# A change to a kernel

A Trainium2 kernel in Tile. Each change is traced through the code before it is run; then its result is given, and at the end why.

## The inputs

From the reference program:

~~~python
kernel_name = 'mk_adaln_d1_jaxref_r4_9b2dc8'
~~~

The reference program's inputs, by name, type and shape:

~~~text
L0_attn_x: float32 [4, 512, 512]
L0_attn_ln1_g: float32 [512]
L0_attn_ln1_b: float32 [512]
L0_attn_ln2_g: float32 [512]
L0_attn_ln2_b: float32 [512]
L0_attn_tm_decay: float32 [512]
L0_attn_tm_first: float32 [512]
L0_attn_tm_mk: float32 [1, 1, 512]
L0_attn_tm_mv: float32 [1, 1, 512]
L0_attn_tm_mr: float32 [1, 1, 512]
L0_attn_Wk: float32 [512, 512]
L0_attn_Wv: float32 [512, 512]
L0_attn_Wr: float32 [512, 512]
L0_attn_Wo: float32 [512, 512]
L0_attn_cm_mk: float32 [1, 1, 512]
L0_attn_cm_mr: float32 [1, 1, 512]
L0_attn_Wkey: float32 [2048, 512]
L0_attn_Wval: float32 [512, 2048]
L0_attn_Wcr: float32 [512, 512]
L0_ffn_Wsh_up: float32 [2, 512, 256]
L0_ffn_Wsh_down: float32 [2, 256, 512]
L0_ffn_Wrt_up: float32 [16, 512, 256]
L0_ffn_Wrt_down: float32 [16, 256, 512]
L0_ffn_W_router: float32 [512, 16]
L0_c: float32 [4, 512]
L0_wmod: float32 [512, 3072]
~~~

## The kernel

This version passes the check below.

~~~python
from contextlib import ExitStack
import concourse.bass as bass
import concourse.tile as tile
from concourse import mybir
from concourse.masks import make_identity
from concourse._compat import with_exitstack
F32 = mybir.dt.float32
I32 = mybir.dt.int32
AF = mybir.ActivationFunctionType
ALU = mybir.AluOpType
AX = mybir.AxisListType
P = 128
B, T, H = 4, 512, 512
NT = T // P
NK = H // P
FF = 4 * H
NF = FF // P
NG = FF // H
D = 256
ND = D // P
E_SH, E_RT = 2, 16
TOP = 2
N = B * T
NTT = B * NT
N_SLOT = (TOP * N - E_RT) // P + E_RT
ROWS = N_SLOT * P
EPS = 1e-5
N_ROW_TILES = 65
AHEAD = 3
NEG = -1e38
(LN1_G, LN1_B, LN2_G, LN2_B, FIRST, MK, MV, MR, CK, CR) = range(10)
(SA, CA, GA, SB, CB, GB) = range(6)
@with_exitstack
def adaln_block(
    ctx: ExitStack,
    tc: tile.TileContext,
    x: bass.AP,
    c_t: bass.AP,
    w_mod: bass.AP,
    vecs: bass.AP,
    wk_t: bass.AP,
    wv_t: bass.AP,
    wr_t: bass.AP,
    wo_t: bass.AP,
    wkey_t: bass.AP,
    wval_t: bass.AP,
    wcr_t: bass.AP,
    sh_up: bass.AP,
    sh_down: bass.AP,
    rt_up: bass.AP,
    rt_down: bass.AP,
    w_router: bass.AP,
    out: bass.AP,
):
    tc_guard = tc.manual_schedule(engines={getattr(mybir.EngineType, e) for e in ("PE", "DVE", "Activation", "Pool", "SP")})
    ctx.enter_context(tc_guard)
    nc = tc.nc
    SMALL = dict(allow_small_or_imprecise_dtypes=True)
    const = ctx.enter_context(tc.tile_pool(name="const", bufs=1))
    wpool = ctx.enter_context(tc.tile_pool(name="w", bufs=8))
    tpool = ctx.enter_context(tc.tile_pool(name="t", bufs=N_ROW_TILES))
    stat = ctx.enter_context(tc.tile_pool(name="stat", bufs=8))
    dram = ctx.enter_context(tc.tile_pool(name="dram", bufs=1, space=bass.MemoryType.DRAM))
    psum = ctx.enter_context(tc.tile_pool(name="psum", bufs=4, space=bass.MemoryType.PSUM))
    def bank(name, tag="ps"):
        return psum.tile([P, 512], F32, tag=tag, name=name)
    def row_tile(name, shape=(P, H)):
        return tpool.tile(list(shape), F32, tag="t", name=name)
    def w_tile(name):
        return wpool.tile([P, NK, H], F32, tag="w", name=name)
    def load_w(src, name, parts=1):
        w = w_tile(name)
        n = NK // parts
        rows = src.rearrange("(k p) o -> p k o", p=P)
        for i in range(parts):
            nc.sync.dma_start(w[:, i * n : (i + 1) * n, :], rows[:, i * n : (i + 1) * n, :])
        return w
    def load_mod(i, parts=1):
        return load_w(w_mod[:, i * H : (i + 1) * H], f"wmod_{i}", parts)
    def load_x(b, t, name):
        xt = row_tile(name)
        nc.sync.dma_start(xt, x[b, t * P : (t + 1) * P, :])
        return xt
    cs = const.tile([P, NK, B], F32, tag="cs", name="cs")
    nc.sync.dma_start(cs, c_t)
    vec = const.tile([P, 10, NK], F32, tag="vec", name="vec")
    nc.sync.dma_start(vec, vecs)
    x1s = [None] * B
    x1s[0] = [load_x(0, t, f"x_0_{t}") for t in range(NT)]
    wm = {CA: load_mod(CA, parts=4), SA: load_mod(SA, parts=4)}
    wk, wv = load_w(wk_t, "wk"), load_w(wv_t, "wv")
    x1s[1] = [load_x(1, t, f"x_1_{t}") for t in range(NT)]
    wr, wo = load_w(wr_t, "wr"), load_w(wo_t, "wo")
    ident = const.tile([P, P], F32, tag="ident", name="ident")
    make_identity(nc, ident)
    minus_half = const.tile([P, 1], F32, tag="mhalf", name="minus_half")
    nc.gpsimd.memset(minus_half, -0.5)
    neg = const.tile([P, 1], F32, tag="neg", name="neg")
    nc.gpsimd.memset(neg, NEG)
    ones = const.tile([P, H], F32, tag="ones", name="ones")
    nc.gpsimd.memset(ones, 1.0)
    csig = const.tile([P, NK, B], F32, tag="csig", name="csig")
    nc.scalar.activation(csig, cs, AF.Sigmoid)
    nc.vector.tensor_mul(cs, cs, csig)
    mod_d = dram.tile([6, B, H], F32, tag="mod", name="mod_d")
    def mod_products(rows):
        ps = bank(f"ps_mod_{rows[0]}", "acc")
        for k in range(NK):
            for j, i in enumerate(rows):
                nc.tensor.matmul(
                    ps[32 * j : 32 * j + B, :],
                    cs[:, k, :],
                    wm[i][:, k, :],
                    start=(k == 0),
                    stop=(k == NK - 1),
                    tile_position=(0, 32 * j),
                )
        return ps
    def mod_rows(rows, ps):
        row = row_tile(f"row_{rows[0]}")
        for j, i in enumerate(rows):
            at = slice(32 * j, 32 * j + B)
            if i in (CA, CB):
                nc.scalar.activation(row[at, :], ps[at, :], AF.Identity, bias=ones[at, 0:1])
            elif i in (SA, SB):
                nc.scalar.activation(row[at, :], ps[at, :], AF.Copy)
            else:
                mag = row_tile(f"mag_{i}")
                nc.scalar.activation(mag[at, :], ps[at, :], AF.Abs)
                nc.gpsimd.tensor_scalar(mag[at, :], mag[at, :], 0.25, None, ALU.max)
                nc.vector.tensor_scalar(row[at, :], ps[at, :], 0.0, 2.0, ALU.is_ge, ALU.mult)
                nc.vector.scalar_tensor_tensor(row[at, :], row[at, :], -1.0, mag[at, :], ALU.add, ALU.mult)
            nc.sync.dma_start(mod_d[i], row[at, :])
    def spread(i, b):
        t = row_tile(f"mod_{i}_{b}")
        nc.sync.dma_start(t, mod_d[i, b : b + 1, :].broadcast_to([P, H]))
        return t
    def spread_first(i):
        ps = bank(f"ps_first_{i}", "ps")
        if i == CA:
            nc.tensor.matmul(ps, ones[0:1, :P], ones[0:1, :], start=True, stop=False)
        for k in range(NK):
            nc.tensor.matmul(
                ps, cs[:, k, 0:1].broadcast_to([P, P]), wm[i][:, k, :], start=(k == 0 and i != CA), stop=(k == NK - 1)
            )
        return ps
    def statistics(src, name):
        st = stat.tile([P, 6], F32, tag="st", name=f"st_{name}")
        nc.vector.bn_stats(st, src)
        mv = stat.tile([P, 2], F32, tag="mv", name=f"mv_{name}")
        nc.vector.bn_aggr(mv, st)
        rstd = stat.tile([P, 1], F32, tag="rstd", name=f"rstd_{name}")
        nc.vector.tensor_scalar(rstd, mv[:, 1:2], EPS, None, ALU.add)
        nc.gpsimd.tensor_tensor(rstd, rstd, minus_half, ALU.pow)
        return mv, rstd
    def modulated(dst, src, s, gain, bias):
        mv, rstd = s
        nc.vector.scalar_tensor_tensor(dst, src, mv[:, 0:1], gain, ALU.subtract, ALU.mult)
        nc.vector.scalar_tensor_tensor(dst, dst, rstd, bias, ALU.mult, ALU.add)
    def shift_of(s, name):
        mv, rstd = s
        nm = stat.tile([P, 1], F32, tag="nm", name=f"nm_{name}")
        nc.vector.scalar_tensor_tensor(nm, mv[:, 0:1], -1.0, rstd, ALU.mult, ALU.mult)
        return nm
    def normed(src, s, name):
        mv, rstd = s
        nm = shift_of(s, name)
        n = row_tile(f"xn_{name}")
        nc.scalar.activation(n, src, AF.Identity, scale=rstd, bias=nm)
        return n
    def turned(xn, k, name, tag):
        ps = bank(f"ps_t_{name}_{k}", tag)
        for t in range(NT):
            nc.tensor.transpose(ps[:, t * P : (t + 1) * P], xn[t][:, k * P : (k + 1) * P], ident)
        return ps
    def affine(ps, k, gain, bias, name):
        hT = row_tile(f"hT_{name}_{k}", (P, T))
        nc.scalar.activation(hT, ps, AF.Identity, scale=vec[:, gain, k : k + 1], bias=vec[:, bias, k : k + 1])
        return hT
    def mixed(hT, k, m, name):
        t = row_tile(f"mix_{name}_{m}_{k}", (P, T))
        nc.scalar.activation(t, hT, AF.Copy, scale=vec[:, m, k : k + 1])
        if m == MR:
            u = row_tile(f"shift_{name}_{m}_{k}", (P, T))
            nc.scalar.activation(u, hT, AF.Copy, scale=inv[:, m - MK, k : k + 1])
            nc.gpsimd.tensor_add(t[:, 1:], t[:, 1:], u[:, : T - 1])
        else:
            nc.vector.scalar_tensor_tensor(
                t[:, 1:], hT[:, : T - 1], inv[:, m - MK, k : k + 1], t[:, 1:], ALU.mult, ALU.add
            )
        return t
    time_mixes, channel_mixes = [None] * B, [None] * B
    spreads = {}
    def time_loads(b):
        if x1s[b] is None:
            x1s[b] = [load_x(b, t, f"x_{b}_{t}") for t in range(NT)]
        spreads[b] = spread(CA, b), spread(SA, b)
    def mix_steps(xn, gain, bias, mixes, out, name, tag):
        ps = turned(xn, 0, name, tag)
        yield
        for k in range(NK):
            hT = affine(ps, k, gain, bias, name)
            for m in mixes:
                out[m].append(mixed(hT, k, m, name))
            if k + 1 < NK:
                ps = turned(xn, k + 1, name, tag)
            yield
    def time_front(b):
        xt = x1s[b]
        ca, sa = spreads.pop(b)
        s0, s1, xn = {}, {}, {}
        def a(t):
            s0[t] = statistics(xt[t], f"ln0_{b}_{t}")
        def m(t):
            modulated(xt[t], xt[t], s0[t], ca, sa)
            s1[t] = statistics(xt[t], f"ln1_{b}_{t}")
        def n(t):
            xn[t] = normed(xt[t], s1[t], f"ln1_{b}_{t}")
        a(0), a(1)
        yield
        m(0)
        yield
        m(1), n(0)
        yield
        a(2), a(3), n(1)
        yield
        m(2)
        yield
        m(3), n(2)
        yield
        n(3)
        yield
        yield
        time_mixes[b] = {i: [] for i in (MK, MV, MR)}
        yield from mix_steps(xn, LN1_G, LN1_B, (MK, MV, MR), time_mixes[b], f"ln1_{b}", "acc")
    def channel_front(b, tag):
        xt = x1s[b]
        s, xn = {}, {}
        for t in range(NT):
            s[t] = statistics(xt[t], f"ln2_{b}_{t}")
            if t >= 1:
                xn[t - 1] = normed(xt[t - 1], s[t - 1], f"ln2_{b}_{t - 1}")
            yield
        xn[NT - 1] = normed(xt[NT - 1], s[NT - 1], f"ln2_{b}_{NT - 1}")
        yield
        yield
        channel_mixes[b] = {i: [] for i in (CK, CR)}
        yield from mix_steps(xn, LN2_G, LN2_B, (CK, CR), channel_mixes[b], f"ln2_{b}", tag)
    def project(w, acts, m, ps):
        for k in range(NK):
            nc.tensor.matmul(ps, w[:, k, m * P : (m + 1) * P], acts[k], start=(k == 0), stop=(k == NK - 1))
    def project_tokens(w, acts, t, ps):
        for k in range(NK):
            nc.tensor.matmul(ps, acts[k][:, t * P : (t + 1) * P], w[:, k, :], start=(k == 0), stop=(k == NK - 1))
    rws = [None] * B
    pend = []
    def flush():
        while pend:
            pend.pop(0)()
    def exponents(b, m, ps_k):
        first = vec[:, FIRST, m : m + 1]
        p, e1, e2 = (row_tile(f"{n}_{b}_{m}", (P, T)) for n in ("p", "e1", "e2"))
        nc.vector.tensor_scalar(p, ps_k, first, NEG, ALU.add, ALU.max)
        nc.vector.scalar_tensor_tensor(e2, ps_k, first, p, ALU.add, ALU.subtract)
        nc.scalar.activation(e2, e2, AF.Exp)
        nc.scalar.activation(e1, p, AF.Exp, scale=-1.0, bias=neg)
        nc.scalar.activation(e1, e1, AF.Copy, scale=0.0)
        return p, e1, e2
    def fraction(b, m, ps_v, p, e1, e2):
        av = row_tile(f"av_{b}_{m}", (P, T))
        nc.gpsimd.tensor_add(p, e1, e2)
        nc.vector.tensor_mul(av, e2, ps_v)
        nc.gpsimd.tensor_add(av, av, e1)
        return p, av
    def gated(b, m, ps_r, p, e2):
        er = row_tile(f"er_{b}_{m}", (P, T))
        nc.scalar.activation(er, ps_r, AF.Exp, scale=-1.0)
        def divide():
            nc.vector.scalar_tensor_tensor(p, er, 1.0, p, ALU.add, ALU.mult)
            nc.vector.reciprocal(p, p)
            nc.gpsimd.tensor_mul(e2, e2, p)
        pend.append(divide)
        rws[b].append(e2)
    def k_step(b, m):
        ps = bank(f"ps_k_{b}_{m}")
        project(wk, time_mixes[b][MK], m, ps)
        yield
        out = exponents(b, m, ps)
        flush()
        return out
    def v_step(b, m, st, tag="ps"):
        ps = bank(f"ps_v_{b}_{m}", tag)
        project(wv, time_mixes[b][MV], m, ps)
        yield
        out = fraction(b, m, ps, *st)
        flush()
        return out
    def r_step(b, m, st):
        ps = bank(f"ps_r_{b}_{m}")
        project(wr, time_mixes[b][MR], m, ps)
        yield
        gated(b, m, ps, *st)
    def o_steps(b):
        flush()
        for t in range(NT):
            ps = bank(f"ps_o_{b}_{t}", "acc")
            project_tokens(wo, rws[b], t, ps)
            yield
            nc.vector.tensor_add(x1s[b][t], x1s[b][t], ps)
        rws[b] = None
    def time_first():
        b = 0
        rws[b] = []
        xt = x1s[b]
        s0 = [statistics(xt[t], f"ln0_{b}_{t}") for t in range(NT)]
        ca = spread_first(CA)
        for t in range(NT):
            nc.vector.scalar_tensor_tensor(xt[t], xt[t], s0[t][0][:, 0:1], ca, ALU.subtract, ALU.mult)
        sa = spread_first(SA)
        s1, xn = {}, {}
        for t in range(NT):
            nc.vector.scalar_tensor_tensor(xt[t], xt[t], s0[t][1], sa, ALU.mult, ALU.add)
            s1[t] = statistics(xt[t], f"ln1_{b}_{t}")
            if t >= 1:
                xn[t - 1] = normed(xt[t - 1], s1[t - 1], f"ln1_{b}_{t - 1}")
        xn[NT - 1] = normed(xt[NT - 1], s1[NT - 1], f"ln1_{b}_{NT - 1}")
        mod_rows((CA, SA), mod_products((CA, SA)))
        time_loads(1)
        wm[GA], wm[CB] = load_mod(GA), load_mod(CB)
        turns = [turned(xn, k, f"ln1_{b}", "acc") for k in range(NK)]
        hTs = []
        mx = time_mixes[b] = {i: [] for i in (MK, MV, MR)}
        kps = [bank(f"ps_k_{b}_{m}") for m in range(NK)]
        for k in range(NK):
            hTs.append(affine(turns[k], k, LN1_G, LN1_B, f"ln1_{b}"))
            mx[MK].append(mixed(hTs[k], k, MK, f"ln1_{b}"))
            for m in range(NK):
                nc.tensor.matmul(
                    kps[m], wk[:, k, m * P : (m + 1) * P], mx[MK][k], start=(k == 0), stop=(k == NK - 1)
                )
        for m in (MV, MR):
            for k in range(NK):
                mx[m].append(mixed(hTs[k], k, m, f"ln1_{b}"))
        yield
        sts = [exponents(b, m, kps[m]) for m in range(2)]
        for m in range(NK):
            st = yield from v_step(b, m, sts[m], "acc")
            if m + 2 < NK:
                sts.append(exponents(b, m + 2, kps[m + 2]))
            yield from r_step(b, m, st)
            if m == 0:
                wm[SB], wm[GB] = load_mod(SB), load_mod(GB)
        time_mixes[b] = None
        rows = (GA, CB, SB, GB)
        ps = mod_products(rows)
        yield
        flush()
        mod_rows(rows, ps)
        yield from o_steps(b)
    def time_mix(b):
        rws[b] = []
        if b + 1 < B:
            time_loads(b + 1)
        for m in range(NK):
            st = yield from k_step(b, m)
            st = yield from v_step(b, m, st)
            yield from r_step(b, m, st)
            if m == 0 and b > 1:
                yield from o_steps(b - 1)
        time_mixes[b] = None
    h3_d = dram.tile([N, H], F32, tag="h3_d", name="h3_d")
    h3s = [None] * B
    wkey, wval = {}, {}
    def load_ff(b, g):
        wkey[b, g] = load_w(wkey_t[:, g * H : (g + 1) * H], f"wkey_{b}_{g}")
        wval[b, g] = load_w(wval_t[g * H : (g + 1) * H, :], f"wval_{b}_{g}")
    def channel_mix(b):
        xk, xr = channel_mixes[b][CK], channel_mixes[b][CR]
        x1, ga = x1s[b], spread(GA, b)
        srs, xres = [], []
        for t in range(NT):
            ps = bank(f"ps_cr_{b}_{t}")
            project_tokens(wcr, xr, t, ps)
            yield
            sr = row_tile(f"sr_{b}_{t}")
            nc.scalar.activation(sr, ps, AF.Sigmoid)
            nc.gpsimd.tensor_mul(sr, sr, ga)
            srs.append(sr)
            if b == 0 and t == 1:
                yield from o_steps(B - 1)
            if t == 0:
                xres = [load_x(b, i, f"xr_{b}_{i}") for i in range(NT)]
            else:
                nc.gpsimd.tensor_mul(x1[t - 1], x1[t - 1], ga)
                nc.gpsimd.tensor_add(x1[t - 1], x1[t - 1], xres[t - 1])
        nc.gpsimd.tensor_mul(x1[NT - 1], x1[NT - 1], ga)
        nc.gpsimd.tensor_add(x1[NT - 1], x1[NT - 1], xres[NT - 1])
        kv = [bank(f"ps_kv_{b}_{t}", "acc") for t in range(NT)]
        def value(f, s):
            w = wval[b, f // NK]
            for t in range(NT):
                nc.tensor.matmul(
                    kv[t], s[:, t * P : (t + 1) * P], w[:, f % NK, :], start=(f == 0), stop=(f == NF - 1)
                )
        held = None
        for f in range(NF):
            ps = bank(f"ps_kk_{b}_{f}")
            project(wkey[b, f // NK], xk, f % NK, ps)
            yield
            s = row_tile(f"s_{b}_{f}", (P, T))
            nc.scalar.activation(s, ps, AF.Sigmoid)
            nc.vector.tensor_mul(s, s, ps)
            if held is not None:
                value(*held)
                yield
            held = (f, s)
            if f % NK == 1:
                g = f // NK + 1
                if g < NG:
                    load_ff(b, g)
                elif b + 1 < B:
                    load_ff(b + 1, 0)
        value(*held)
        yield
        for t in range(NT):
            nc.vector.tensor_mul(srs[t], srs[t], kv[t])
            nc.vector.tensor_add(x1[t], x1[t], srs[t])
        channel_mixes[b] = None
    gates = const.tile([P, TOP, NTT], F32, tag="gates", name="gates")
    picks = [const.tile([P, NTT, E_RT], F32, tag=f"pick_{i}", name=f"pick_{i}") for i in range(TOP)]
    sums = const.tile([P, NTT + 1, E_RT], F32, tag="sums", name="sums")
    slot_of = const.tile([P, TOP, NTT], F32, tag="slot_of", name="slot_of")
    row_of = const.tile([P, TOP, NTT], F32, tag="row_of", name="row_of")
    def channel_back(b):
        cb, sb = spread(CB, b), spread(SB, b)
        xt = x1s[b]
        s, xn = {}, {}
        def m(t):
            xn[t] = row_tile(f"h3r_{b}_{t}")
            modulated(xn[t], xt[t], s[t], cb, sb)
        def store(t):
            nc.sync.dma_start(h3_d[(b * NT + t) * P : (b * NT + t + 1) * P, :], xn[t])
        for t in range(NT):
            s[t] = statistics(xt[t], f"ln3_{b}_{t}")
            yield
            if t >= 1:
                m(t - 1)
                yield
            if t >= 2:
                store(t - 2)
        m(NT - 1)
        yield
        store(NT - 2), store(NT - 1)
        if b == B - 1:
            for earlier in range(b):
                rows_of(earlier)
        h3s[b] = []
        ps = turned(xn, 0, f"ln3_{b}", "ps")
        yield
        for k in range(NK):
            h = row_tile(f"h3_{b}_{k}", (P, T))
            nc.scalar.activation(h, ps, AF.Copy)
            h3s[b].append(h)
            if k + 1 < NK:
                ps = turned(xn, k + 1, f"ln3_{b}", "ps")
            yield
        ps = bank(f"ps_l_{b}")
        for k in range(NK):
            nc.tensor.matmul(
                ps[32 * k : 32 * (k + 1), :], router[:, k, :], h3s[b][k], start=True, stop=True, tile_position=(0, 32 * k)
            )
        yield
        lT = row_tile(f"lT_{b}", (P, T))
        nc.scalar.activation(lT, ps, AF.Copy)
        yield
        ps_l = bank(f"ps_lt_{b}")
        for t in range(NT):
            nc.tensor.transpose(ps_l[:, t * P : (t + 1) * P], lT[:, t * P : (t + 1) * P], ident)
        yield
        wide = [P, NT, E_RT]
        tiles = slice(b * NT, (b + 1) * NT)
        def small(name, n=NT, dtype=F32):
            return stat.tile([P, n], dtype, tag=name, name=f"{name}_{b}", bufs=1)
        def table(name):
            return stat.tile(wide, F32, tag=name, name=f"{name}_{b}", bufs=1)
        def over(t):
            return t[:, :, None].broadcast_to(wide)
        logits = table("logits")
        nc.vector.tensor_reduce(
            logits,
            ps_l.rearrange("p (t k e) -> p t k e", t=NT, k=NK)[:, :, :, :E_RT].rearrange("p t k e -> p t e k"),
            AX.X,
            ALU.add,
        )
        red, total, probs = small("red"), small("total"), table("probs")
        nc.vector.tensor_reduce(red, logits, AX.X, ALU.max)
        nc.vector.tensor_tensor(probs, logits, over(red), ALU.subtract)
        nc.scalar.activation(probs, probs, AF.Exp)
        yield
        nc.vector.tensor_reduce(total, probs, AX.X, ALU.add)
        nc.vector.reciprocal(total, total)
        nc.vector.tensor_tensor(probs, probs, over(total), ALU.mult)
        for i in range(TOP):
            top, pick = gates[:, i, tiles], picks[i][:, tiles, :]
            nc.vector.tensor_reduce(top, probs, AX.X, ALU.max)
            nc.vector.tensor_tensor(pick, probs, over(top), ALU.is_equal)
            nc.vector.tensor_tensor(pick, pick, order[:, None, :].broadcast_to(wide), ALU.mult)
            rank = small("rank")
            nc.vector.tensor_reduce(rank, pick, AX.X, ALU.max)
            nc.vector.tensor_tensor(pick, pick, over(rank), ALU.is_equal)
            if i == 0:
                nc.vector.scalar_tensor_tensor(probs, pick, -2.0, probs, ALU.mult, ALU.add)
                yield
        both = table("both")
        nc.vector.tensor_add(both, picks[0][:, tiles, :], picks[1][:, tiles, :])
        yield
        ps_n = bank(f"ps_n_{b}")
        W = NT * E_RT
        for j, mat in enumerate((ahead, ones[:, :P])):
            nc.tensor.matmul(ps_n[:, j * W : (j + 1) * W], mat, both.rearrange("p t e -> p (t e)"), start=True, stop=True)
        yield
        for t in range(NT):
            n = b * NT + t
            nc.vector.tensor_add(sums[:, n + 1, :], sums[:, n, :], ps_n[:, W + t * E_RT : W + (t + 1) * E_RT])
        place = table("place")
        nc.vector.tensor_tensor(
            place, sums[:, tiles, :], ps_n[:, :W].rearrange("p (t e) -> p t e", e=E_RT), ALU.add
        )
        pos = stat.tile([P, TOP, NT], F32, tag="pos", name=f"pos_{b}", bufs=1)
        for i in range(TOP):
            nc.vector.tensor_tensor(probs, picks[i][:, tiles, :], place, ALU.mult)
            nc.vector.tensor_reduce(pos[:, i, :], probs, AX.X, ALU.add)
        pos_i = stat.tile([P, TOP, NT], I32, tag="pos_i", name=f"pos_i_{b}", bufs=1)
        part = stat.tile([P, TOP, NT], I32, tag="part", name=f"part_{b}", bufs=1)
        nc.vector.tensor_copy(pos_i, pos)
        nc.vector.tensor_scalar(part, pos_i, 7, None, ALU.arith_shift_right)
        nc.vector.tensor_copy(slot_of[:, :, tiles], part)
        nc.vector.tensor_scalar(pos_i, pos_i, P - 1, None, ALU.bitwise_and)
        nc.vector.tensor_copy(row_of[:, :, tiles], pos_i)
        yield
    y_d = dram.tile([ROWS, H], F32, tag="y_d", name="y_d")
    def expert_tile(name):
        w = wpool.tile([P, NK * D + ND * H], F32, tag="w", name=name)
        wu = w[:, : NK * D].rearrange("p (k d) -> p k d", k=NK)
        wd = w[:, NK * D :].rearrange("p (k h) -> p k h", k=ND)
        return wu, wd
    def load_shared(e):
        wu, wd = expert_tile(f"wsh_{e}")
        nc.sync.dma_start(wu, sh_up[e].rearrange("(k p) d -> p k d", p=P))
        nc.sync.dma_start(wd, sh_down[e].rearrange("(k p) h -> p k h", p=P))
        return wu, wd
    plan = {}
    at_rows = {}
    def rows_of(b):
        for i in range(TOP):
            t = row_tile(f"at_row_{b}_{i}", (P, NT, P))
            shape = [P, NT, P]
            tiles = slice(b * NT, (b + 1) * NT)
            nc.vector.tensor_tensor(
                t, ramp[:, None, :].broadcast_to(shape), row_of[:, i, tiles, None].broadcast_to(shape), ALU.is_equal
            )
            nc.gpsimd.tensor_tensor(t, t, number[:, tiles, None].broadcast_to(shape), ALU.mult)
            at_rows[b, i] = t
    def dispatch():
        NC = TOP * NTT
        def small(name, n, dtype=F32, p=P):
            return const.tile([p, n], dtype, tag=name, name=name)
        rows_of(B - 1)
        table = row_tile("table", (P, E_RT, E_RT))
        nc.vector.tensor_tensor(
            table, sums[:, NTT, :, None].broadcast_to(square), fills[:, None, :].broadcast_to(square), ALU.is_gt
        )
        n_slots, ends, first = small("n_slots", E_RT), small("ends", E_RT), small("first", E_RT)
        nc.vector.tensor_reduce(n_slots, table, AX.X, ALU.add)
        nc.vector.tensor_tensor(table, upto, n_slots[:, None, :].broadcast_to(square), ALU.mult)
        nc.vector.tensor_reduce(ends, table, AX.X, ALU.add)
        nc.vector.tensor_sub(first, ends, n_slots)
        start = const.tile([P, TOP, NTT], F32, tag="start", name="start")
        for i in range(TOP):
            nc.vector.tensor_tensor(
                picks[i], picks[i], first[:, None, :].broadcast_to([P, NTT, E_RT]), ALU.mult
            )
            nc.vector.tensor_reduce(start[:, i, :], picks[i], AX.X, ALU.add)
        nc.vector.tensor_add(slot_of, slot_of, start)
        yield
        ps_rows = bank("ps_rows")
        for b in range(B):
            t = row_tile(f"at_slot_{b}", (P, TOP, NT, N_SLOT))
            tiles = slice(b * NT, (b + 1) * NT)
            for i in range(TOP):
                shape = [P, NT, N_SLOT]
                nc.vector.tensor_tensor(
                    t[:, i],
                    ramp[:, None, :N_SLOT].broadcast_to(shape),
                    slot_of[:, i, tiles, None].broadcast_to(shape),
                    ALU.is_equal,
                )
            if b:
                products(b - 1, held, ps_rows)
            held = t
            yield
        products(B - 1, held, ps_rows)
        behind = row_tile("behind", (1, N_SLOT // 2 + 1, E_RT))
        expert, expert_i = small("expert", N_SLOT, p=1), small("expert_i", N_SLOT, I32, p=1)
        for lo in (0, N_SLOT // 2 + 1):
            hi = min(lo + N_SLOT // 2 + 1, N_SLOT)
            shape = [1, hi - lo, E_RT]
            nc.vector.tensor_tensor(
                behind[:, : hi - lo],
                ends[0:1, None, :].broadcast_to(shape),
                ramp[0:1, lo:hi, None].broadcast_to(shape),
                ALU.is_le,
            )
            nc.vector.tensor_reduce(expert[:, lo:hi], behind[:, : hi - lo], AX.X, ALU.add)
        nc.vector.tensor_scalar(expert_i, expert, float(E_RT - 1), None, ALU.min)
        pos = small("pos_all", NC)
        nc.vector.scalar_tensor_tensor(
            pos,
            slot_of.rearrange("p i n -> p (i n)"),
            float(P),
            row_of.rearrange("p i n -> p (i n)"),
            ALU.mult,
            ALU.add,
        )
        pos_i = small("pos_all_i", NC, I32)
        nc.vector.tensor_copy(pos_i, pos)
        yield
        by_slot = row_tile("by_slot", (N_SLOT, P))
        nc.vector.tensor_copy(by_slot, ps_rows[:N_SLOT, :P])
        yield
        ps = bank("ps_token")
        nc.tensor.transpose(ps[:, :N_SLOT], by_slot, ident[:N_SLOT, :N_SLOT])
        token = small("token", N_SLOT, I32)
        nc.vector.tensor_copy(token, ps[:, :N_SLOT])
        plan.update(expert_i=expert_i, token=token, pos_i=pos_i)
        yield
    def products(b, at_slot, ps_rows):
        for i in range(TOP):
            for t in range(NT):
                nc.tensor.matmul(
                    ps_rows[:N_SLOT, :P],
                    at_slot[:, i, t, :],
                    at_rows[b, i][:, t, :],
                    start=(b == 0 and i == 0 and t == 0),
                    stop=(b == B - 1 and i == TOP - 1 and t == NT - 1),
                )
    def shared_experts(b):
        mid = []
        for wu, _ in shared:
            for m in range(ND):
                ps = bank(f"ps_up_sh_{b}_{len(mid)}")
                for k in range(NK):
                    nc.tensor.matmul(
                        ps, wu[:, k, m * P : (m + 1) * P], h3s[b][k], start=(k == 0), stop=(k == NK - 1)
                    )
                yield
                act = row_tile(f"mid_{b}_{len(mid)}", (P, T))
                nc.scalar.activation(act, ps, AF.Gelu)
                mid.append(act)
        h3s[b] = None
        for t in range(NT):
            ps = bank(f"ps_down_sh_{b}_{t}", "acc")
            for j, act in enumerate(mid):
                nc.tensor.matmul(
                    ps,
                    act[:, t * P : (t + 1) * P],
                    shared[j // ND][1][:, j % ND, :],
                    start=(j == 0),
                    stop=(j == len(mid) - 1),
                )
            yield
            add = row_tile(f"add_{b}_{t}")
            nc.vector.tensor_mul(add, ps, gbs[b])
            nc.vector.tensor_add(x1s[b][t], x1s[b][t], add)
            contribution(b, t)
    def fetch(s):
        xg = row_tile(f"xg_{s}")
        nc.gpsimd.indirect_dma_start(
            out=xg,
            out_offset=None,
            in_=h3_d,
            in_offset=bass.IndirectOffsetOnAxis(ap=plan["token"][:, s : s + 1], axis=0),
        )
        e = nc.sync.value_load(plan["expert_i"][0:1, s : s + 1], min_val=0, max_val=E_RT - 1)
        wu, wd = expert_tile(f"wrt_{s}")
        nc.sync.dma_start(wu, rt_up[bass.ds(e, 1)].rearrange("o (k p) d -> p (o k) d", p=P))
        nc.sync.dma_start(wd, rt_down[bass.ds(e, 1)].rearrange("o (k p) h -> p (o k) h", p=P))
        return xg, wu, wd
    def turn(s, xg, wu, wd):
        ps = bank(f"ps_xt_{s}")
        for k in range(NK):
            nc.tensor.transpose(ps[:, k * P : (k + 1) * P], xg[:, k * P : (k + 1) * P], ident)
        xt = row_tile(f"xt_{s}", (P, NK, P))
        nc.vector.tensor_copy(xt.rearrange("p k t -> p (k t)"), ps)
        return s, xt, wu, wd
    def up(s, xt, wu, wd):
        ps = bank(f"ps_up_{s}")
        for k in range(NK):
            nc.tensor.matmul(ps[:, :D], xt[:, k, :], wu[:, k, :], start=(k == 0), stop=(k == NK - 1))
        act = row_tile(f"act_{s}", (P, D))
        nc.scalar.activation(act, ps[:, :D], AF.Gelu)
        return s, act, wd
    def turn_mid(s, act, wd):
        ps = bank(f"ps_at_{s}", "acc")
        for j in range(ND):
            nc.tensor.transpose(ps[:, j * P : (j + 1) * P], act[:, j * P : (j + 1) * P], ident)
        at = row_tile(f"at_{s}", (P, ND, P))
        nc.vector.tensor_copy(at.rearrange("p k t -> p (k t)"), ps[:, : ND * P])
        return s, at, wd
    def down(s, at, wd):
        ps = bank(f"ps_down_{s}", "acc")
        for j in range(ND):
            nc.tensor.matmul(ps, at[:, j, :], wd[:, j, :], start=(j == 0), stop=(j == ND - 1))
        y = row_tile(f"y_{s}")
        nc.scalar.activation(y, ps, AF.Copy)
        return s, y
    def keep(s, y):
        nc.sync.dma_start(y_d[s * P : (s + 1) * P, :], y)
    def slots():
        steps = [turn, up, turn_mid, down, keep]
        flight = [None] * len(steps)
        ready = [fetch(s) for s in range(AHEAD)]
        for s in range(N_SLOT + len(steps) - 1):
            args = (s, *ready.pop(0)) if s < N_SLOT else None
            for i, step in enumerate(steps):
                done = step(*args) if args is not None else None
                args, flight[i] = flight[i], done
            if s + AHEAD < N_SLOT:
                ready.append(fetch(s + AHEAD))
    added = {}
    def contribution(b, t):
        added[b, t] = added.get((b, t), 0) + 1
        if added[b, t] == 2:
            nc.sync.dma_start(out[b, t * P : (t + 1) * P, :], x1s[b][t])
    def combine(b):
        def rows(t):
            n = b * NT + t
            ys = []
            for i in range(TOP):
                y = row_tile(f"y_{i}_{n}")
                c = i * NTT + n
                nc.gpsimd.indirect_dma_start(
                    out=y,
                    out_offset=None,
                    in_=y_d,
                    in_offset=bass.IndirectOffsetOnAxis(ap=plan["pos_i"][:, c : c + 1], axis=0),
                )
                ys.append(y)
            return ys
        got = [rows(t) for t in range(NT)]
        yield
        yield
        for t in range(NT):
            y0, y1 = got[t]
            n = b * NT + t
            nc.scalar.activation(y1, y1, AF.Copy, scale=gates[:, 1, n : n + 1])
            nc.vector.scalar_tensor_tensor(y0, y0, gates[:, 0, n : n + 1], y1, ALU.mult, ALU.add)
            nc.vector.tensor_mul(y0, y0, gbs[b])
            nc.vector.tensor_add(x1s[b][t], x1s[b][t], y0)
            yield
            contribution(b, t)
    def weave(main, back, per=1):
        for _ in main:
            for _ in range(per):
                next(back, None)
    def drain(back):
        for _ in back:
            pass
    def chained(*parts):
        for p in parts:
            yield from p()
    inv = const.tile([P, 5, NK], F32, tag="inv", name="inv")
    nc.vector.tensor_scalar(inv, vec[:, MK : CR + 1, :], -1.0, 1.0, ALU.mult, ALU.add)
    first = time_first()
    next(first)
    order = const.tile([P, E_RT], F32, tag="order", name="order")
    nc.gpsimd.iota(order, pattern=[[-1, E_RT]], base=E_RT, channel_multiplier=0, **SMALL)
    ramp = const.tile([P, P], F32, tag="ramp", name="ramp")
    nc.gpsimd.iota(ramp, pattern=[[1, P]], base=0, channel_multiplier=0, **SMALL)
    number = const.tile([P, NTT], F32, tag="number", name="number")
    nc.gpsimd.iota(number, pattern=[[P, NTT]], base=0, channel_multiplier=1, **SMALL)
    fills = const.tile([P, NTT], F32, tag="fills", name="fills")
    nc.gpsimd.iota(fills, pattern=[[P, NTT]], base=0, channel_multiplier=0, **SMALL)
    nc.gpsimd.memset(sums[:, 0, :], 0.0)
    ahead = const.tile([P, P], F32, tag="ahead", name="ahead")
    nc.gpsimd.affine_select(
        ahead, ones[:, :P], pattern=[[1, P]], base=0, channel_multiplier=-1, compare_op=ALU.is_gt, fill=0.0
    )
    square = [P, E_RT, E_RT]
    upto = const.tile(square, F32, tag="upto", name="upto")
    nc.gpsimd.affine_select(
        upto,
        ones[:, 0:1, None].broadcast_to(square),
        pattern=[[1, E_RT], [-1, E_RT]],
        base=0,
        channel_multiplier=0,
        compare_op=ALU.is_ge,
        fill=0.0,
    )
    router = const.tile([P, NK, 32], F32, tag="router", name="router")
    nc.gpsimd.memset(router, 0.0)
    back = time_front(1)
    next(back)
    weave(first, back)
    drain(back)
    nc.sync.dma_start(router[:, :, :E_RT], w_router.rearrange("(k p) e -> p k e", p=P))
    for b in range(1, B):
        if b + 1 < B:
            back = chained(lambda: time_front(b + 1))
        else:
            wcr = load_w(wcr_t, "wcr")
            load_ff(0, 0)
            back = channel_front(0, "acc")
        weave(time_mix(b), back)
        drain(back)
    for b in range(B):
        parts = []
        if b + 1 < B:
            parts.append(lambda: channel_front(b + 1, "ps"))
        if b >= 1:
            parts.append(lambda: channel_back(b - 1))
        back = chained(*parts)
        weave(channel_mix(b), back)
        drain(back)
    shared = [load_shared(e) for e in range(E_SH)]
    gbs = [spread(GB, b) for b in range(B)]
    back = chained(lambda: channel_back(B - 1), dispatch)
    for b in range(B // 2):
        weave(shared_experts(b), back, 2)
    drain(back)
    slots()
    back = chained(*[lambda b=b: combine(b) for b in (0, 1, 2, 3)])
    for b in range(B // 2, B):
        weave(shared_experts(b), back, 2)
    drain(back)
_VECS = ["ln1_g", "ln1_b", "ln2_g", "ln2_b", "tm_first", "tm_mk", "tm_mv", "tm_mr", "cm_mk", "cm_mr"]
def kernel(**inputs):
    import numpy as _np
    import concourse.bacc as _bacc
    import concourse.tile as _tile
    from concourse import mybir as _mybir
    from concourse.bass_utils import run_bass_kernel_spmd as _run
    a = {k: _np.asarray(v) for k, v in inputs.items()}
    vecs = _np.stack([a[f"L0_attn_{n}"].reshape(NK, P) for n in _VECS])
    laid = {
        "x": a["L0_attn_x"],
        "c_t": a["L0_c"].reshape(B, NK, P).transpose(2, 1, 0),
        "w_mod": a["L0_wmod"],
        "vecs": vecs.transpose(2, 0, 1),
        "wk_t": a["L0_attn_Wk"].T,
        "wv_t": a["L0_attn_Wv"].T,
        "wr_t": a["L0_attn_Wr"].T,
        "wo_t": a["L0_attn_Wo"].T,
        "wkey_t": a["L0_attn_Wkey"].T,
        "wval_t": a["L0_attn_Wval"].T,
        "wcr_t": a["L0_attn_Wcr"].T,
        "sh_up": a["L0_ffn_Wsh_up"],
        "sh_down": a["L0_ffn_Wsh_down"],
        "rt_up": a["L0_ffn_Wrt_up"],
        "rt_down": a["L0_ffn_Wrt_down"],
        "w_router": a["L0_ffn_W_router"],
    }
    nc = _bacc.Bacc("TRN2", target_bir_lowering=False, num_devices=1)
    arrays, args = {}, []
    for name, v in laid.items():
        v = _np.ascontiguousarray(v)
        arrays[f"in_{name}_dram"] = v
        dt = _mybir.dt.from_np(v.dtype)
        args.append(nc.dram_tensor(f"in_{name}_dram", v.shape, dt, kind="ExternalInput").ap())
    args.append(nc.dram_tensor("out_0_dram", (B, T, H), F32, kind="ExternalOutput").ap())
    with _tile.TileContext(nc) as tc:
        adaln_block(tc, *args)
    r = _run(nc, [arrays], core_ids=[0])
    return r.results[0]["out_0_dram"]
~~~

## The check

Each version is built for the chip and then run in the instruction-level simulator with its race detector on. The run must end, and the outputs must be finite and agree with the reference within bounds. A version can fail by a data race, a semaphore race, a deadlock, NaN or inf, wrong values, a read of memory that it has not written, or a refusal by the build. The simulator fills memory that was never written with NaN and refuses most reads of bytes that still belong to an earlier tile. Tile gives a tile its slot at its first write; tiles of one tag take their slots in the order in which the code first writes them, while other ready work may be reordered; a deadlock over slots is found when the kernel is built.

## Change 1, to the kernel above

~~~diff
--- before.py
+++ after.py
@@ -26,6 +26,7 @@
 ROWS = N_SLOT * P
 EPS = 1e-5
 N_ROW_TILES = 65
+N_FIRST = 41
 AHEAD = 3
 NEG = -1e38
 (LN1_G, LN1_B, LN2_G, LN2_B, FIRST, MK, MV, MR, CK, CR) = range(10)
@@ -150,7 +151,7 @@
         mv = stat.tile([P, 2], F32, tag="mv", name=f"mv_{name}")
         nc.vector.bn_aggr(mv, st)
         rstd = stat.tile([P, 1], F32, tag="rstd", name=f"rstd_{name}")
-        nc.vector.tensor_scalar(rstd, mv[:, 1:2], EPS, None, ALU.add)
+        nc.gpsimd.tensor_scalar(rstd, mv[:, 1:2], EPS, None, ALU.add)
         nc.gpsimd.tensor_tensor(rstd, rstd, minus_half, ALU.pow)
         return mv, rstd
     def modulated(dst, src, s, gain, bias):
@@ -160,7 +161,7 @@
     def shift_of(s, name):
         mv, rstd = s
         nm = stat.tile([P, 1], F32, tag="nm", name=f"nm_{name}")
-        nc.vector.scalar_tensor_tensor(nm, mv[:, 0:1], -1.0, rstd, ALU.mult, ALU.mult)
+        nc.gpsimd.tensor_scalar(nm, mv[:, 0:1], rstd, -1.0, ALU.mult, ALU.mult)
         return nm
     def normed(src, s, name):
         mv, rstd = s
@@ -253,10 +254,6 @@
         for k in range(NK):
             nc.tensor.matmul(ps, acts[k][:, t * P : (t + 1) * P], w[:, k, :], start=(k == 0), stop=(k == NK - 1))
     rws = [None] * B
-    pend = []
-    def flush():
-        while pend:
-            pend.pop(0)()
     def exponents(b, m, ps_k):
         first = vec[:, FIRST, m : m + 1]
         p, e1, e2 = (row_tile(f"{n}_{b}_{m}", (P, T)) for n in ("p", "e1", "e2"))
@@ -266,42 +263,35 @@
         nc.scalar.activation(e1, p, AF.Exp, scale=-1.0, bias=neg)
         nc.scalar.activation(e1, e1, AF.Copy, scale=0.0)
         return p, e1, e2
-    def fraction(b, m, ps_v, p, e1, e2):
+    def gated(b, m, ps_r, p, e1, e2):
+        er = row_tile(f"er_{b}_{m}", (P, T))
+        nc.gpsimd.tensor_add(p, e1, e2)
+        nc.scalar.activation(er, ps_r, AF.Exp, scale=-1.0)
+        return er
+    def fraction(b, m, ps_v, p, e1, e2, er):
         av = row_tile(f"av_{b}_{m}", (P, T))
-        nc.gpsimd.tensor_add(p, e1, e2)
+        nc.vector.scalar_tensor_tensor(p, er, 1.0, p, ALU.add, ALU.mult)
+        nc.vector.reciprocal(p, p)
         nc.vector.tensor_mul(av, e2, ps_v)
         nc.gpsimd.tensor_add(av, av, e1)
-        return p, av
-    def gated(b, m, ps_r, p, e2):
-        er = row_tile(f"er_{b}_{m}", (P, T))
-        nc.scalar.activation(er, ps_r, AF.Exp, scale=-1.0)
-        def divide():
-            nc.vector.scalar_tensor_tensor(p, er, 1.0, p, ALU.add, ALU.mult)
-            nc.vector.reciprocal(p, p)
-            nc.gpsimd.tensor_mul(e2, e2, p)
-        pend.append(divide)
-        rws[b].append(e2)
+        nc.gpsimd.tensor_mul(av, av, p)
+        rws[b].append(av)
     def k_step(b, m):
         ps = bank(f"ps_k_{b}_{m}")
         project(wk, time_mixes[b][MK], m, ps)
         yield
-        out = exponents(b, m, ps)
-        flush()
-        return out
-    def v_step(b, m, st, tag="ps"):
-        ps = bank(f"ps_v_{b}_{m}", tag)
-        project(wv, time_mixes[b][MV], m, ps)
-        yield
-        out = fraction(b, m, ps, *st)
-        flush()
-        return out
+        return exponents(b, m, ps)
     def r_step(b, m, st):
         ps = bank(f"ps_r_{b}_{m}")
         project(wr, time_mixes[b][MR], m, ps)
         yield
-        gated(b, m, ps, *st)
+        return gated(b, m, ps, *st)
+    def v_step(b, m, st, er, tag="ps"):
+        ps = bank(f"ps_v_{b}_{m}", tag)
+        project(wv, time_mixes[b][MV], m, ps)
+        yield
+        fraction(b, m, ps, *st, er)
     def o_steps(b):
-        flush()
         for t in range(NT):
             ps = bank(f"ps_o_{b}_{t}", "acc")
             project_tokens(wo, rws[b], t, ps)
@@ -338,23 +328,22 @@
                 nc.tensor.matmul(
                     kps[m], wk[:, k, m * P : (m + 1) * P], mx[MK][k], start=(k == 0), stop=(k == NK - 1)
                 )
-        for m in (MV, MR):
+        for m in (MR, MV):
             for k in range(NK):
                 mx[m].append(mixed(hTs[k], k, m, f"ln1_{b}"))
         yield
         sts = [exponents(b, m, kps[m]) for m in range(2)]
         for m in range(NK):
-            st = yield from v_step(b, m, sts[m], "acc")
+            er = yield from r_step(b, m, sts[m])
             if m + 2 < NK:
                 sts.append(exponents(b, m + 2, kps[m + 2]))
-            yield from r_step(b, m, st)
+            yield from v_step(b, m, sts[m], er, "acc")
             if m == 0:
                 wm[SB], wm[GB] = load_mod(SB), load_mod(GB)
         time_mixes[b] = None
         rows = (GA, CB, SB, GB)
         ps = mod_products(rows)
         yield
-        flush()
         mod_rows(rows, ps)
         yield from o_steps(b)
     def time_mix(b):
@@ -363,8 +352,8 @@
             time_loads(b + 1)
         for m in range(NK):
             st = yield from k_step(b, m)
-            st = yield from v_step(b, m, st)
-            yield from r_step(b, m, st)
+            er = yield from r_step(b, m, st)
+            yield from v_step(b, m, st, er)
             if m == 0 and b > 1:
                 yield from o_steps(b - 1)
         time_mixes[b] = None
@@ -539,6 +528,11 @@
         nc.vector.tensor_copy(row_of[:, :, tiles], pos_i)
         yield
     y_d = dram.tile([ROWS, H], F32, tag="y_d", name="y_d")
+    def clear_rest():
+        zero = row_tile("zero")
+        nc.gpsimd.memset(zero, 0.0)
+        for s in range(N_FIRST, N_SLOT):
+            nc.sync.dma_start(y_d[s * P : (s + 1) * P, :], zero)
     def expert_tile(name):
         w = wpool.tile([P, NK * D + ND * H], F32, tag="w", name=name)
         wu = w[:, : NK * D].rearrange("p (k d) -> p k d", k=NK)
@@ -632,7 +626,9 @@
         nc.tensor.transpose(ps[:, :N_SLOT], by_slot, ident[:N_SLOT, :N_SLOT])
         token = small("token", N_SLOT, I32)
         nc.vector.tensor_copy(token, ps[:, :N_SLOT])
-        plan.update(expert_i=expert_i, token=token, pos_i=pos_i)
+        used = small("used", 1, I32, p=1)
+        nc.vector.tensor_copy(used, ends[0:1, E_RT - 1 : E_RT])
+        plan.update(expert_i=expert_i, token=token, pos_i=pos_i, used=used)
         yield
     def products(b, at_slot, ps_rows):
         for i in range(TOP):
@@ -644,8 +640,7 @@
                     start=(b == 0 and i == 0 and t == 0),
                     stop=(b == B - 1 and i == TOP - 1 and t == NT - 1),
                 )
-    def shared_experts(b):
-        mid = []
+    def shared_up(b, mid):
         for wu, _ in shared:
             for m in range(ND):
                 ps = bank(f"ps_up_sh_{b}_{len(mid)}")
@@ -658,6 +653,7 @@
                 nc.scalar.activation(act, ps, AF.Gelu)
                 mid.append(act)
         h3s[b] = None
+    def shared_down(b, mid):
         for t in range(NT):
             ps = bank(f"ps_down_sh_{b}_{t}", "acc")
             for j, act in enumerate(mid):
@@ -716,16 +712,18 @@
         return s, y
     def keep(s, y):
         nc.sync.dma_start(y_d[s * P : (s + 1) * P, :], y)
-    def slots():
+    def slots(lo, hi):
         steps = [turn, up, turn_mid, down, keep]
         flight = [None] * len(steps)
-        ready = [fetch(s) for s in range(AHEAD)]
-        for s in range(N_SLOT + len(steps) - 1):
-            args = (s, *ready.pop(0)) if s < N_SLOT else None
+        ready = [fetch(s) for s in range(lo, lo + AHEAD)]
+        for s in range(lo, hi + len(steps) - 1):
+            if s >= hi:
+                yield
+            args = (s, *ready.pop(0)) if s < hi else None
             for i, step in enumerate(steps):
                 done = step(*args) if args is not None else None
                 args, flight[i] = flight[i], done
-            if s + AHEAD < N_SLOT:
+            if s + AHEAD < hi:
                 ready.append(fetch(s + AHEAD))
     added = {}
     def contribution(b, t):
@@ -803,6 +801,7 @@
     next(back)
     weave(first, back)
     drain(back)
+    clear_rest()
     nc.sync.dma_start(router[:, :, :E_RT], w_router.rearrange("(k p) e -> p k e", p=P))
     for b in range(1, B):
         if b + 1 < B:
@@ -824,14 +823,18 @@
         drain(back)
     shared = [load_shared(e) for e in range(E_SH)]
     gbs = [spread(GB, b) for b in range(B)]
+    mids = [[] for _ in range(B)]
     back = chained(lambda: channel_back(B - 1), dispatch)
-    for b in range(B // 2):
-        weave(shared_experts(b), back, 2)
+    weave(shared_up(0, mids[0]), back, 3)
+    weave(chained(*[lambda f=f, b=b: f(b, mids[b]) for f, b in ((shared_up, 1), (shared_down, 0), (shared_down, 1))]), back, 2)
     drain(back)
-    slots()
-    back = chained(*[lambda b=b: combine(b) for b in (0, 1, 2, 3)])
-    for b in range(B // 2, B):
-        weave(shared_experts(b), back, 2)
+    ups = chained(*[lambda b=b: shared_up(b, mids[b]) for b in (2, 3)])
+    weave(slots(0, N_FIRST), ups)
+    used = nc.values_load(plan["used"][0:1, 0:1], min_val=0, max_val=N_SLOT)
+    with tc.If(used > N_FIRST):
+        drain(slots(N_FIRST, N_SLOT))
+    back = chained(*[lambda b=b: combine(b) for b in range(B)])
+    weave(chained(lambda: ups, lambda: shared_down(2, mids[2]), lambda: shared_down(3, mids[3])), back, 2)
     drain(back)
 _VECS = ["ln1_g", "ln1_b", "ln2_g", "ln2_b", "tm_first", "tm_mk", "tm_mv", "tm_mr", "cm_mk", "cm_mr"]
 def kernel(**inputs):
~~~

### Trace

1. The diff, hunk by hunk.
- `N_FIRST = 41` is a new constant.
- `statistics` and `shift_of`: the EPS add and the product `nm` move from DVE to Pool (stat tags `rstd`, `nm`).
- `pend`/`flush` go. `gated` now makes `p = e1+e2` and `er`. `fraction` divides, makes `av` and appends it to `rws`.
- `time_first`/`time_mix`: r runs before v, and in `time_first` the MR mixes come before MV.
- `clear_rest`: one `t` tile, and six DMAs into `y_d`.
- `used`: a const I32 [1,1] copied from `ends`.
- `shared_experts` splits into `shared_up` and `shared_down`, with `mids`.
- `slots(lo, hi)` becomes a generator. Slots 41..46 run inside `tc.If(used > N_FIRST)`.

2. Pool operands. `nc.gpsimd.tensor_scalar(nm, mv[:, 0:1], rstd, -1.0, ALU.mult, ALU.mult)` reads two [P,1] F32 values in SBUF and writes a third. Per the Trainium skill, GpSimd cannot access PSUM, and none of these is in PSUM. The value is mean·rstd·(−1), as before. `rstd` is written by Pool's `pow` before the product, and Tile tracks that dependency. The EPS add reads `mv` after `bn_aggr`, which is a tracked DVE→Pool edge. Stat tags keep 8 slots, and the lifetimes of `mv` and `rstd` still end at the same consumers.

3. Does the r/v reordering keep the algebra? Old: av = e2·v+e1, p = (er+1)(e1+e2), result av/p. New `gated`: `nc.gpsimd.tensor_add(p, e1, e2)`, with `er` from `ps_r`. New `fraction`: `p` becomes (er+1)·p and is inverted, `av = e2*ps_v`, `+e1`, `*p`. The result is the same. `p` is overwritten only after `exponents` used it for `e1` and `e2`; program order and Tile's WAR edge hold that. The arguments `(b, m, ps, *st, er)` fill `p, e1, e2, er`. With the divide no longer deferred, every `rws[b].append(av)` is traced before `o_steps` reads the list: m=3's v_step ends before `o_steps(0)`, and `o_steps(b-1)` runs inside time_mix(b).

4. PSUM in `time_first`. `kps` fills all four `ps` slots. `exponents` for m=0 and 1 finishes with two banks, so r_step(0,0) finds a free one. Then `exponents` takes kps[2], r_step(0,1) runs with kps[3] live, and later trips have more room. v stays in `acc`, beside one `turned` bank of the back generator. There is no shortage.

5. `t` slots (65). In `time_first`, late: x 8, spreads 2, two sets of mixes 24, xn 4, hT and u 2. At trip m=1, sts[1], sts[2] and sts[3] are 9, `er` 1, `av` up to 2. That is about 52. In `time_mix(2)`/`(3)`: x 16, spreads 2, mixes 24, xn 4, transients 2, `rws` at most 5, then p, e1, e2, er and av 5, about 58. The old form carried p, av and er across the three tiles of the next exponents (6), so the new peak is not higher. `zero` comes after `drain(back)` and dies after its six DMAs.

6. `clear_rest`. N_SLOT = 4080//128 + 16 = 47, so s = 41..46 and rows 5248..6015 get zeros. `zero` is [P,512] F32, matching 128 rows by 512. The Pool memset precedes the DMAs. Later `keep(s)` in the If writes the same rows of the DRAM tile `y_d`. Is that an unordered write? `y_d` is a Tile tile, so the WAW is tracked, as are the later indirect reads.

7. `used`. `ends[0:1, 15:16]` is the inclusive sum of slots, an integer of at most 47, copied to I32 in dispatch before the `drain(back)` that precedes the load. Bounds 0..47 fit. If used is at most 41, every pos is below 5248 and was written by slots 0..40. If it is larger, the If supplies 41..46. Either way no gathered row is unwritten.

8. The generator `slots(0, 41)`: `ready` starts with 0,1,2. At s=0, turn(0) runs and fetch(3) follows. At s=20, turn(20), up(19), turn_mid(18), down(17), keep(16). s=37 fetches 40. For s=41..44 it yields first, then the tail runs; keep(40) falls at s=44, so flight is empty. Second call: fetch 41,42,43, loop s=41..50, keep(46) at s=50. All are complete.

9. What is open across the If? Four yields give `ups` four steps: act 0..2 are made, and `ps_up_sh_2_3` is written but its Gelu is traced after the If. The body needs `ps` for ps_xt and ps_up. Would the held bank stall it? Allocation is from a free pool: `x1s` tiles already stay live through hundreds of `t` tiles. Three `ps` banks remain, each freed by readers inside the body. No cycle. `acc` is all free. Expert tiles in `w` have eight slots, two held by `shared`.

10. `weave(shared_up(0, mids[0]), back, 3)`: 12 steps of `back`, then 12 yields by 2 give 24, against 21 in channel_back and 8 in dispatch. At worst `ps_rows`, one main bank and one or two back banks are live, within four. Row tiles: x 16, gbs 4, h3s 16, at_rows 8, mids replacing freed h3s, h3r 4 and a few temporaries, in the fifties.

11. Tail. `ups` resumes through `lambda: ups`, so mids 2 and 3 reach four acts each before their `shared_down`. `contribution` counts two per (b,t): for b=0,1 shared first, for 2,3 either order. x1s additions are DVE in program order, and the out DMA follows the second. Live rows: x 16, gbs 4, mids 8, h3s 4, y about 16, well below 65.

12. SBUF bytes. `t` 65·2048 = 133120, `w` 8·8192 = 65536, sum 198656. Const: 2856 (cs through csig), 3520 (gates, picks, sums, places), 2832 (inv through router), 1140 (dispatch) and `used` 4, sum 10352. Stat is 1488. Total 210496 against about 208 KiB, so about 2300 remain. Rounding the small tiles to 32 bytes costs about 900 more, and `used` adds at most 32 of that. It fits.

13. Weighing. No certain fault was met. The riskiest access is the conditional rewrite of `y_d` with `ps_up_sh_2_3` open across the branch; the zeros from `clear_rest` and three spare banks close it. The printed lines do not show how `nc.values_load` and the If are built under the manual schedule, which is the remaining risk. The forecast is a pass.

Verdict before the run: it passes the check (chance of passing: 79 in 100).

### Result

The version deadlocked.

~~~text
DeadlockException: Deadlock detected!
Tile ps_xt_41_5486 (needed by I-5437, BassTileConditionalBlock from kernel.py::834) is waiting for a slot of tag 'ps' of pool 'psum' (bufs=4); only 1 of that tag's slots is held (by ps_up_sh_2_3_5417), but this control-flow block can't start until as many are free as its body uses.
If the tiles on a line above must be live at the same time, raise bufs= for their tag or give some of them another tag.
  line 874, in kernel: with _tile.TileContext(nc) as tc:
~~~

## Trying a fix

The message says that the conditional block needs as many free 'ps' slots as its body uses. The pool has four, and `ps_up_sh_2_3` holds one. The tail of `slots(0, N_FIRST)` yields four times, so `weave` advances `ups` four steps: the fourth traces the Gelu of the third bank, then the matmuls into `ps_up_sh_2_3`, and stops at the yield. Its Gelu is traced after the block and the manual schedule keeps that order, so neither can go first. Step 9 counted three spare banks as enough, but the block is entered as one unit. The line at fault is `weave(slots(0, N_FIRST), ups)` with `ups` suspended. A repair must read that bank before the branch and open no other. One extra `next(ups)` would open the first bank of batch 3, so `ups` must end with batch 2.

~~~diff
--- before.py
+++ after.py
@@ -829,11 +829,12 @@
     weave(chained(*[lambda f=f, b=b: f(b, mids[b]) for f, b in ((shared_up, 1), (shared_down, 0), (shared_down, 1))]), back, 2)
     drain(back)
-    ups = chained(*[lambda b=b: shared_up(b, mids[b]) for b in (2, 3)])
+    ups = shared_up(2, mids[2])
     weave(slots(0, N_FIRST), ups)
+    drain(ups)
     used = nc.values_load(plan["used"][0:1, 0:1], min_val=0, max_val=N_SLOT)
     with tc.If(used > N_FIRST):
         drain(slots(N_FIRST, N_SLOT))
     back = chained(*[lambda b=b: combine(b) for b in range(B)])
-    weave(chained(lambda: ups, lambda: shared_down(2, mids[2]), lambda: shared_down(3, mids[3])), back, 2)
+    weave(chained(lambda: shared_up(3, mids[3]), lambda: shared_down(2, mids[2]), lambda: shared_down(3, mids[3])), back, 2)
     drain(back)
 _VECS = ["ln1_g", "ln1_b", "ln2_g", "ln2_b", "tm_first", "tm_mk", "tm_mv", "tm_mr", "cm_mk", "cm_mr"]
~~~

Draining `ups` traces the fourth Gelu before the branch, so all four 'ps' slots can be free. For 't', 16 x, 4 gbs, 4 mids and 4 h3s tiles stay live, 28 in all; even 30 body tiles fit within 65. For 'w', two shared tiles leave six slots for six expert tiles, which is exact. Batch 3 still meets all its steps afterwards. The remaining risk is a fault in the register load or the conditional block that the deadlock hid. Chance of passing: 83 in 100.

The patched version passed the check.

The run confirms that the deadlock is gone; the patched version was not run on a chip. It cures the fault: the fourth Gelu moves before the branch, and batch 3 followed the block anyway, so no overlap is given up. "`ups` must end with batch 2" is too strong: draining both batches there would also leave no bank open. "A repair must read that bank before the branch" is too strong as well: tracing all of `ups` after the block would leave no bank open either. The pass does not show whether `used` exceeded 41, so the body's execution is unproven.

## Why change 1 failed

The deciding rule comes from the message: a control-flow block starts only when as many slots of a tag are free as its body uses. Where a manual schedule orders the block and the reader's engine, as here, a reader traced after the block cannot free one for it. Before the change, `slots()` was straight code with no `If`, and `shared_experts(2)` began only after it, so none of its banks was open there.

On a chip. The build stops while the instructions are being ordered, so no program exists and nothing reaches a chip.

The trace in hindsight. Step 9 reached the right place: it traced the four steps, named the bank and noted that its Gelu comes after the If. It then closed the question with "Three `ps` banks remain, each freed by readers inside the body. No cycle."

That assumed slots are handed out tile by tile inside the body, as in straight code. The comparison with `x1s` does not carry over: those are `t` tiles in unrolled code, while a control-flow block has to start as a unit. The body first-writes twelve `ps` tiles, `ps_xt` and `ps_up` for slots 41 to 46, against `bufs=4`. It does reuse slots, but it needs all four free when it starts: the block was refused with three free and built once none was held. A held slot whose only reader follows the block was the warning visible in the printed code.

Step 13 ranked this place as the riskiest but rested its pass on the same three banks. The yield counts in step 10 (21 and 8) and the byte total in step 12 (210496) recount correctly. No second fault showed: the patched version passed.

To carry over. When generator work is woven up to a `tc.If`, list every tile written before the block whose last reader is traced after it. Under a manual schedule like this one, take the slots of those that the body itself does not use from the tag's `bufs`; what remains must cover every slot of the tag that the body uses, already when the block starts. Reuse inside the body limits that number to `bufs`, but it does not let the block start with fewer.
